# A change to a kernel

A Trainium2 kernel in raw Bass. Each change is traced through the code before it is run; then its result is given, and at the end why.

## The inputs

The reference program's inputs, by name, type and shape:

~~~text
x: float32 [8, 128, 512]
ctx_4096: float32 [8, 128, 512]
L0_attn_Wqk_w: float32 [128, 512]
L0_attn_Wqk_b: float32 [128]
L0_attn_Wv_w: float32 [64, 512]
L0_attn_Wv_b: float32 [64]
L0_attn_Wo_w: float32 [512, 64]
L0_attn_Wo_b: float32 [512]
L0_ffn_W: float32 [512, 512]
L0_ffn_b: float32 [512]
L0_ffn_A: float32 [64, 512]
L0_ffn_B: float32 [512, 64]
L0_ffn_gate_w: float32 [4, 512]
L0_ffn_gate_b: float32 [4]
L1_attn_codes_attn: int32 [4, 512, 512]
L1_attn_scales_attn: float32 [4, 512, 8]
L1_attn_codes_gu: int32 [2, 1792, 512]
L1_attn_scales_gu: float32 [2, 1792, 8]
L1_attn_codes_down: int32 [512, 1792]
L1_attn_scales_down: float32 [512, 28]
L1_attn_lora_A_h: float32 [6, 16, 512]
L1_attn_lora_A_down: float32 [16, 1792]
L1_attn_lora_B_attn: float32 [4, 512, 16]
L1_attn_lora_B_gu: float32 [2, 1792, 16]
L1_attn_lora_B_down: float32 [512, 16]
L1_xattn_Wq: float32 [512, 512]
L1_xattn_bq: float32 [512]
L1_xattn_Wk: float32 [512, 512]
L1_xattn_bk: float32 [512]
L1_ffn_gate_t: int32 [1792, 512]
L1_ffn_up_t: int32 [1792, 512]
L1_ffn_down_t: int32 [512, 1792]
L1_ffn_gate_s: float32 [1792]
L1_ffn_up_s: float32 [1792]
L1_ffn_down_s: float32 [512]
~~~

## The kernel

This version passes the check below. Parts that the changes do not touch are left out, as marked.

~~~python
from contextlib import ExitStack
import numpy as np
import concourse.bass as bass
from concourse import mybir
F32 = mybir.dt.float32
F32R = mybir.dt.float32r
I32 = mybir.dt.int32
ALU = mybir.AluOpType
ACT = mybir.ActivationFunctionType
AX = mybir.AxisListType
P = 128
NT = 8
# ... lines 13 to 17 left out
HEADS, HD = 8, 8
HA = HEADS * HD
HR = HA + HEADS
# ... lines 21 to 74 left out
def plan(phase, t):
    if t >= len(PLAN[phase]):
        return []
    first = PLAN_END[phase] - sum(PLAN[phase][t:])
    return list(range(first, first + PLAN[phase][t]))
AF0 = 1
def decoder_kernel(nc, i, out):
    kq_dram = nc.dram_tensor("kq", (P, KD, T), F32, kind="Internal").ap()
    beta_dram = nc.dram_tensor("beta", (1, T), F32, kind="Internal").ap()
    ctx = ExitStack()
    with ctx:
        def sb(name, shape, dt=F32):
            return ctx.enter_context(nc.sbuf_tensor(name, shape, dt))
        def sem(name):
            return ctx.enter_context(nc.semaphore(name))
        x = sb("x", [P, NT, D])
        xh = sb("xh", [P, KD, T], F32R)
        xl = sb("xl", [P, KD, T], F32R)
        line = sb("line", [P, 8, CH])
        codes = sb("codes", [P, RING, CH], I32)
        scales = sb("scales", [P, RING, CH])
        wst = sb("wst", [P, CH])
        wh = sb("wh", [P, 2, 2 * CH], F32R)
        wl = sb("wl", [P, 2, 2 * CH], F32R)
        b_gu = sb("b_gu", [3 * RG, 2, 2 * P])
        b_st = sb("b_st", [3 * RG, 2, 2 * P], F32R)
        ah = sb("ah", [P, KD, 3 * RG], F32R)
        al = sb("al", [P, KD, 3 * RG], F32R)
        th = sb("th", [3 * RG, T], F32R)
        ff_s = sb("ff_s", [P, 2, 2])
        arena = sb("arena", [P, NF * T])
        fold = sb("fold", [P, NF, D])
        rbuf = sb("rbuf", [P, 2, D])
        ident = sb("ident", [P, P])
        st = sb("st", [P, 2, 6])
# ... lines 110 to 115 stand in the diff
        lmT = sb("lmT", [P, 2, P])
        probT = lmT
        prob = sb("prob", [P, 2, P])
        s_qkv = sb("s_qkv", [P, 3 * KD * NB])
        qk_b = sb("qk_b", [HA, 2])
        k_bm = sb("k_bm", [HA, HEADS])
        head_m = sb("head_m", [HR, HEADS])
        head_s = sb("head_s", [HR, HA])
        v_b = sb("v_b", [P, HEADS * HD])
        g_b = sb("g_b", [P, NR])
        q_b = sb("q_b", [P, KD])
        k_b = sb("k_b", [P, KD])
        wb = sb("wb", [P, 2 * KD + 1])
        ones = sb("ones", [1, P])
        ds = sb("ds", [P, D])
        lora_r = ds[0:O_ROW + R1, :]
        kq_s = ds[:, :].rearrange("p (e t) -> p e t", e=KD)
        beta_s = b_gu[0:1, 0, 0:P]
        hT = arena[:, :].rearrange("p (f t) -> p f t", f=NF)
        def carve(memory, start, n):
            return memory[:, start:start + n], start + n
        at = 0
        wsum, at = carve(arena, at, KD * D)
        woT, at = carve(arena, at, KD * D)
        shared, at = carve(arena, at, KD * D)
        xT_at = at
        xT, at = carve(arena, at, KD * T)
        wo0, at = carve(arena, at, D)
        agT, at = carve(arena, at, KD * (RMAX + NR))
        bT0, at = carve(arena, at, D)
        ctxT_r, at = carve(arena, at, 2 * D)
        bT_d, at = carve(arena, at, D)
        a_d, at = carve(arena, at, DT * P)
        q_a, at = carve(arena, at, 2 * P)
        rec, at = carve(arena, at, 2 * P)
        assert at <= NF * T
        qkvT = shared[:, 0:KD * 3 * HA].rearrange("p (j c) -> p j c", j=KD)
        wsum, woT, shared, xT, agT = (m.rearrange("p (j c) -> p j c", j=KD) for m in (wsum, woT, shared, xT, agT))
        w0T = mT = wq1 = shared
        q_a, rec = (m.rearrange("p (s t) -> p s t", s=2) for m in (q_a, rec))
# ... lines 156 to 159 left out
        kqT, at = carve(arena, 0, KD * T)
        beta, at = carve(arena, at, T)
        assert at <= xT_at
        ctx1, at = carve(arena, xT_at + KD * T, NT * D)
# ... lines 164 to 168 left out
        at = 0
        attT, at = carve(fold_flat, at, 2 * P)
        mz, at = carve(fold_flat, at, P)
        kx, at = carve(fold_flat, at, 2 * HEADS * P)
        pT, at = carve(fold_flat, at, 2 * HEADS * P)
        vx, at = carve(fold_flat, at, 2 * HEADS * (HR + HD))
        attT, kx, pT, vx = (attT.rearrange("p (s t) -> p s t", s=2), kx.rearrange("p (s h t) -> p s h t", s=2, h=HEADS),
                            pT.rearrange("p (s h t) -> p s h t", s=2, h=HEADS), vx.rearrange("p (s c) -> p s c", s=2))
        v_own = vx.rearrange("p s (h c) -> p s h c", h=HEADS)[:, :, :, 0:HD]
        v_ones = vx[:, :, 0:HEADS * (HR + 1)].rearrange("p s (h c) -> p s h c", h=HEADS)[:, :, :, HA]
        KQ_F0, CTX_SLOT = NF - 6, NF - 2
        assert at <= CTX_SLOT * D
        kq_w = fold[:, KQ_F0:KQ_F0 + KD, :]
        ctx_r = fold[:, CTX_SLOT:NF, :]
        aT_gu = rbuf[:, 1, 0:KD * 3 * RG].rearrange("p (j c) -> p j c", j=KD)
        bank = [ctx.enter_context(nc.psum_tensor(f"bank{n}", [P, 512], F32)) for n in range(2)]
        heads_ps = ctx.enter_context(nc.psum_tensor("bank2345", [P, 4, 512], F32))
        bank += [heads_ps[:, n, :] for n in range(4)]
        bank += [ctx.enter_context(nc.psum_tensor(f"bank{n}", [P, 512], F32)) for n in (6, 7)]
        def gate_bank(s, tg):
            return bank[4 * s + tg][:, :]
        def up_bank(s, tg):
            return bank[4 * s + TG + tg][:, :]
        def x_small(b, n):
            return small[:, b % 2, 4 * (b // 2 % 2) + n:4 * (b // 2 % 2) + n + 1]
        in_x = [sem(f"in_x{n}") for n in range(4)]
        in_qk, in_bias, in_xn, in_wo0 = sem("in_qk"), sem("in_bias"), sem("in_xn"), sem("in_wo0")
        in_ffn0, in_lora, in_agu = sem("in_ffn0"), sem("in_lora"), sem("in_agu")
        in_ctx = [sem(f"in_ctx{n}") for n in range(2)]
        in_codes = [sem(f"in_codes{n}") for n in range(RING)]
        in_gu = [sem(f"in_gu{n}") for n in range(2)]
        in_ctx1, in_kq, in_wk, in_wq, in_ds = sem("in_xctx"), sem("in_kq"), sem("in_wk"), sem("in_wq"), sem("in_ds")
        in_tgu = [sem(f"in_tgu{n}") for n in range(2)]
        in_ts = [sem(f"in_ts{n}") for n in range(2)]
        in_tdn = sem("in_tdn")
        consts = sem("consts")
        ident_ready = sem("ident_ready")
        dve_step = sem("dve_step")
        pool_step = sem("pool_step")
        lines_drawn, joined, scaled = sem("lines_drawn"), sem("joined"), sem("scaled")
        hi_ready, w_ready = sem("hi_ready"), sem("w_ready")
        b_hi, b_ready = sem("b_hi"), sem("b_ready")
        a_hi, a_ready, t_ps, t_hi, t_ready = sem("a_hi"), sem("a_ready"), sem("t_ps"), sem("t_hi"), sem("t_ready")
        fold_ready, fold_kept = sem("fold_ready"), sem("fold_kept")
        ln_stats, ln_rstd, ln_sum, ln_done = sem("ln_stats"), sem("ln_rstd"), sem("ln_sum"), sem("ln_done")
# ... lines 214 to 220 stand in the diff
        gate_ps, up_ps, sil_ready, h_ready = (sem(n) for n in ("gate_ps", "up_ps", "sil_ready", "h_ready"))
        dn_hi, dn_ready, hu_used, d_ps = sem("dn_hi"), sem("dn_ready"), sem("hu_used"), sem("d_ps")
        kw_ps, kw_ready, kq_ps, kq_ready, kq_out = (sem(n) for n in ("kw_ps", "kw_ready", "kq_ps", "kq_ready", "kq_out"))
        x_ps, x_max, x_exp, xpT_ps, xpT_ready, xo_ps = (sem(n) for n in ("x_ps", "x_max", "x_exp", "xpT_ps", "xpT_ready", "xo_ps"))
        t_cast, t_gate_ps, t_up_ps, t_sil, t_h = (sem(n) for n in ("t_cast", "t_gate_ps", "t_up_ps", "t_sil", "t_h"))
        t_dhi, t_dlo, t_used, t_d_ps = (sem(n) for n in ("t_dhi", "t_dlo", "t_used", "t_d_ps"))
        out_done = sem("out_done")
        pool_seen, sp_seen = sem("pool_seen"), sem("sp_seen")
        block = ctx.enter_context(nc.Block())
        def chunk_dmas(c):
            return 1 if c < C_O else 3
        def codes_landed(eng, c):
            eng.wait_ge(in_codes[c % RING], 16 * sum(chunk_dmas(n) for n in range(c % RING, c + 1, RING)))
        def gu_slot(s):
            return (C_GU + 2 * s) % RING
        @block.sync
        def _(sp):
            sp.dma_start(qkvT, i["qkvT"]).then_inc(in_qk, 16)
            for n in range(4):
                sp.dma_start(xT[:, :, 2 * n * P:2 * (n + 1) * P], i["xT"][:, :, 2 * n * P:2 * (n + 1) * P]).then_inc(in_x[n], 16)
                if n == 0:
                    sp.dma_start(qk_b[:, :], i["qk_b"]).then_inc(in_bias, 16)
                    sp.dma_start(head_m[:, :], i["head_m"]).then_inc(in_bias, 16)
                    sp.dma_start(head_s[:, :], i["head_s"]).then_inc(in_bias, 16)
                    sp.dma_start(v_b[:, :], i["v_b"].partition_broadcast(P)).then_inc(in_bias, 16)
                    sp.dma_start(g_b[:, :], i["g_b"].partition_broadcast(P)).then_inc(in_bias, 16)
                    sp.dma_start(s_qkv[:, :], i["s_qkv"]).then_inc(in_bias, 16)
                    sp.dma_start(q_b[:, :], i["q_b"]).then_inc(in_bias, 16)
                    sp.dma_start(k_b[:, :], i["k_b"]).then_inc(in_bias, 16)
                    for c in range(RING):
                        sp.dma_start(codes[:, c, :], i["c_qkv"][c]).then_inc(in_codes[c], 16)
            sp.dma_start(x[:, :, :], i["x"]).then_inc(in_xn, 16)
            sp.dma_start(wo0[0:65, :], i["wo0"]).then_inc(in_wo0, 16)
            sp.dma_start(aT_gu, i["aT_gu"]).then_inc(in_agu, 16)
# ... lines 255 to 279 left out
            for c in range(RING, PLAN_END[0] + RING):
                load_chunk(c)
                if c == PLAN_END[0]:
                    sp.wait_ge(qkv_ps, NT)
# ... lines 284 to 288 left out
            sp.wait_ge(o_ps, NT)
# ... lines 290 to 347 left out
        def _(pe):
# ... lines 349 to 352 left out
            def qkv(b):
                if b == 0:
                    pe.wait_ge(in_qk, 16)
                if b % 2 == 0:
                    pe.wait_ge(in_x[b // 2], 16)
                if b >= 1:
                    pe.wait_ge(qk_ready, b)
                    pe.wait_ge(v_ready, b)
                t = slice(b * P, (b + 1) * P)
                for n in range(2):
                    for k in range(KD):
                        pe.matmul(bank[0][0:HA, n * P:(n + 1) * P], qkvT[:, k, n * HA:(n + 1) * HA], xT[:, k, t],
                                  start=(k == 0), stop=(k == KD - 1))
                for k in range(KD):
                    last = pe.matmul(bank[0][:, 2 * P:2 * P + HA], xT[:, k, t], qkvT[:, k, 2 * HA:3 * HA], start=(k == 0), stop=(k == KD - 1))
                last.then_inc(qkv_ps, 1)
            def scores(b):
                pe.wait_ge(qk_ready, b + 1)
                if b >= 2:
                    pe.wait_ge(p_ready, b - 1)
                for n in range(2):
                    last = pe.matmul(bank[2 + 2 * (b % 2) + n][:, :], q_a[0:HA, b % 2, :],
                                     kx[0:HA, b % 2, 4 * n:4 * n + 4, :].rearrange("p h t -> p (h t)"), start=True, stop=True)
                last.then_inc(s_ps, 1)
            def max_rows(b):
                pe.wait_ge(max_ready, b + 1)
                if b >= 2:
                    pe.wait_ge(ln_sum, b - 1)
                pe.transpose(bank[7][0:HR, 0:P], mz[:, 0:HR], ident[:, :]).then_inc(max_ps, 1)
            def scores_T(b):
                pe.wait_ge(aug_ready, b + 1)
                for h in range(HEADS):
                    last = pe.matmul(bank[2 + 2 * (b % 2) + h // 4][:, h % 4 * P:(h % 4 + 1) * P], kx[0:HR, b % 2, h, :], q_a[0:HR, b % 2, :],
                                     start=True, stop=True)
                last.then_inc(sT_ps, 1)
            def heads_out(b):
                pe.wait_ge(p_ready, b + 1)
                pe.wait_ge(v_ready, b + 1)
                if b >= 1:
                    pe.wait_ge(att_ready, b)
                for h in range(HEADS):
                    last = pe.matmul(bank[1][0:HR, 0:P], vx[:, b % 2, h * HR:(h + 1) * HR], pT[:, b % 2, h, :],
                                     start=(h == 0), stop=(h == HEADS - 1))
                last.then_inc(pv_ps, 1)
            def spread_sums(b):
                pe.wait_ge(rec_ready, b + 1)
                pe.matmul(bank[1][0:HA, P:2 * P], head_s[HA:HR, :], rec[HA:HR, b % 2, :], start=True, stop=True).then_inc(rb_ps, 1)
            def o_proj(b):
                pe.wait_ge(att_ready, b + 1)
                if b == 0:
                    pe.wait_ge(in_wo0, 16)
                pe.matmul(bank[7][:, :], attT[0:HA + 1, b % 2, :], wo0[0:HA + 1, :], start=True, stop=True).then_inc(o_ps, 1)
            def x_T(layer, b):
                pe.wait_ge(ln_done, layer * NT + b + 1)
                if layer or b:
                    pe.wait_ge(xt_ready, layer * NT + b)
                transpose_tile(b, x[:, b, :], bank[6])
            def key_weights(c):
                if c == 0:
                    pe.wait_ge(p_ready, NT)
                    pe.wait_ge(in_wk, 16 * KD)
                    pe.wait_ge(in_wq, 16)
                for d in range(KD):
                    last = pe.matmul(bank[2 + c][:, :], wk1[d][:, c * P:(c + 1) * P], wq1[:, d, :], start=(d == 0), stop=(d == KD - 1))
                last.then_inc(kw_ps, 1)
            def key_biases():
                for n in range(2 * KD):
                    e = slice(n % KD * P, (n % KD + 1) * P)
                    for d in range(KD):
                        lhs, rhs = (wq1[:, d, e], k_b) if n < KD else (wk1[d][:, e], q_b)
                        pe.matmul(bank[0][:, n:n + 1], lhs, rhs[:, d:d + 1], start=(d == 0), stop=(d == KD - 1))
                for d in range(KD):
# ... lines 425 to 454 stand in the diff
                if b >= 2:
                    pe.wait_ge(sim_exp, b - 1)
                for k in range(KD):
                    last = pe.matmul(bank[2 + b % 2][:, 0:P], xT[:, k, b * P:(b + 1) * P], ctxT_r[:, b % 2, k, :],
                                     start=(k == 0), stop=(k == KD - 1))
                last.then_inc(sim_ps, 1)
            def context(b):
                pe.wait_ge(sim_p, b + 1)
                if b >= 2:
                    pe.wait_ge(ln_sum, NT + b - 1)
                pe.matmul(bank[4 + b % 2][:, :], prob[:, b % 2, :], ctx_r[:, b % 2, :], start=True, stop=True).then_inc(cx_ps, 1)
            def keys(b):
                if b >= 2:
                    pe.wait_ge(kq_ready, b - 1)
                for e in range(KD):
                    for c in range(KD):
                        pe.matmul(bank[b % 2][:, e * P:(e + 1) * P], kq_w[:, c, e * P:(e + 1) * P], ctxT_r[:, b % 2, c, :],
                                  start=(c == 0), stop=(c == KD - 1))
            def key_bias(b):
                if b >= 1:
                    pe.wait_ge(kq_ready, b)
                for c in range(KD):
                    last = pe.matmul(bank[7][0:1, 0:P], wb[:, KD + c:KD + c + 1], ctxT_r[:, b % 2, c, :], start=(c == 0), stop=(c == KD - 1))
                last.then_inc(kq_ps, 1)
            pe.wait_ge(kw_ready, KD + 1)
            sims(0)
            for t in range(NT + 2):
                if 1 <= t <= NT:
                    context(t - 1)
                if t < NT:
                    keys(t)
                if t + 1 < NT:
                    sims(t + 1)
                if t >= 2:
                    x_T(1, t - 2)
# ... lines 490 to 524 left out
            for t in range(NT + 2):
# ... lines 526 to 531 left out
                if t >= 2:
                    x_T(2, t - 2)
# ... lines 534 to 666 left out
                            pe.matmul(dst, wh[:, s, c:c + P], xh[:, k, cols], start=(k == 0), stop=False)
                            last = pe.matmul(dst, wh[:, s, c:c + P], xl[:, k, cols], start=False, stop=(k == KD - 1))
                        last.then_inc(done, 1)
            pe.wait_ge(ln_sum, 5 * NT)
            pe.wait_ge(xl_ready, 2 * NT)
            with pe.Fori(0, NF // 2) as n:
                for s in range(2):
                    t_gu_tile(s, 2 * n + s)
            pe.wait_ge(t_h, 2 * NF + 4)
            down(t_dlo, ((xh, wh), (xl, wh)), t_used, t_d_ps)
        @block.scalar
        def _(act):
            def lines(c, slot):
                for line_n, freed in DRAWN:
                    if not (isinstance(c, int) and c == 0):
                        act.wait_ge(joined, DQ * (c - 1) + freed)
                    a, b = LINES[line_n]
                    nc.scalar.activation(line[:, line_n, :], codes[:, slot, :], ACT.Copy, bias=b, scale=a).then_inc(lines_drawn, 1)
            def early_lines(c):
                codes_landed(act, c)
                lines(c, c % RING)
            def gu_lines(s, n, half):
                act.wait_ge(in_gu[s], 64 * (n + 1))
                lines(C_GU + 4 * n + 2 * s + half, gu_slot(s) + half)
            def x_T_out(m, n=6, dst=xT, there=xt_ps, done=xt_ready):
                act.wait_ge(there, m + 1)
                b = m % NT
                nc.scalar.activation(dst[:, :, b * P:(b + 1) * P], bank[n][:, :].rearrange("p (k t) -> p k t", k=KD),
                                     ACT.Copy).then_inc(done, 1)
            def norm_tail(m):
                act.wait_ge(ln_rstd, m + 1)
                nc.scalar.activation(x[:, m % NT, :], rbuf[:, m % 2, :], ACT.Identity, bias=rstd[:, m % 2, 2:3],
                                     scale=rstd[:, m % 2, 1:2]).then_inc(ln_done, 1)
            def key_weights_out(c):
# ... lines 701 to 707 stand in the diff
                    act.wait_ge(sT_ps, b - 1)
                nc.scalar.activation(q_a[0:HA, b % 2, :], bank[0][0:HA, 0:P], ACT.Identity, bias=qk_b[:, 0:1])
                for h in range(HEADS):
# ... lines 711 to 732 stand in the diff
                        key_weights_out(c)
                        early_lines(after + 1)
                        if c == 0:
                            norm_tail(NT - 1)
                    key_weights_out(KD - 1)
                    act.wait_ge(kw_ps, KD + 1)
                    nc.scalar.activation(wb[:, 0:2 * KD], bank[0][:, 0:2 * KD], ACT.Copy)
                    nc.scalar.activation(wb[0:1, 2 * KD:2 * KD + 1], bank[0][0:1, 2 * KD:2 * KD + 1], ACT.Copy).then_inc(kw_ready, 1)
                if t == 0:
                    act.wait_ge(in_agu, 16)
                    nc.scalar.activation(ah[:, :, :], aT_gu, ACT.Copy).then_inc(a_hi, 1)
            def sims_exp(b):
                act.wait_ge(sim_max, b + 1)
                if b >= 2:
                    act.wait_ge(cx_ps, b - 1)
                nc.scalar.activation(prob[:, b % 2, :], bank[2 + b % 2][:, 0:P], ACT.Exp, bias=small[:, b % 2, 0:1],
                                     scale=float(P) ** -0.5, accum_out=small[:, b % 2, 1:2]).then_inc(sim_exp, 1)
            sims_exp(0)
            for t in range(NT + 2):
                for c in plan(2, t):
                    early_lines(c + 1)
                if 1 <= t <= NT:
                    norm_tail(NT + t - 1)
                if t >= 2:
                    x_T_out(NT + t - 2)
                if t + 1 < NT:
                    sims_exp(t + 1)
                if t < NT:
                    act.wait_ge(kq_ps, t + 1)
                    if t >= 1:
                        act.wait_ge(kq_out, 32 * t)
                    for e in range(KD):
                        nc.scalar.activation(kq_s[:, e, :], bank[t % 2][:, e * P:(e + 1) * P], ACT.Identity, bias=wb[:, e:e + 1])
                    nc.scalar.activation(beta_s, bank[7][0:1, 0:P], ACT.Identity, bias=wb[0:1, 2 * KD:2 * KD + 1]).then_inc(kq_ready, 1)
            for t in range(NT + 2):
                if 1 <= t <= NT:
# ... lines 769 to 771 left out
                    nc.scalar.activation(lmT[0:RMAX, (t - 1) % 2, :], bank[7][0:RMAX, 0:P], ACT.Copy).then_inc(lmT_ready, 1)
                if t >= 2:
                    norm_tail(2 * NT + t - 2)
                for c in plan(3, t):
                    early_lines(c + 1)
                if t >= 2:
                    x_T_out(2 * NT + t - 2)
            def gu_hi(s, chunk, half):
                act.wait_ge(scaled, chunk + 1)
                nc.scalar.activation(wh[:, s, half * CH:(half + 1) * CH], wst[:, :], ACT.Copy).then_inc(hi_ready, 1)
            def gu_lora_hi(s):
                nc.scalar.activation(b_st[:, s, :], b_gu[:, s, :], ACT.Copy).then_inc(b_hi, 1)
            for c in plan(4, 0):
                if c + 1 < C_GU:
                    early_lines(c + 1)
            gu_lines(0, 0, 0)
            for c in range(KD):
                act.wait_ge(m_ps, c + 1)
                nc.scalar.activation(mT[:, c, :], bank[2 + c][:, :], ACT.Copy, scale=1.0 / 3.0).then_inc(m_ready, 1)
# ... lines 791 to 799 left out
            for tg in range(TG):
                act.wait_ge(t_ps, tg + 1)
                nc.scalar.activation(th[:, tg * 512:(tg + 1) * 512], bank[2 + tg][0:3 * RG, :], ACT.Copy).then_inc(t_hi, 1)
            def silu_table():
                nc.scalar.activation(small[0:1, 1, 31:32], minus_half[0:1, :], ACT.Silu)
# ... lines 805 to 825 left out
            def hidden_hi(half, s, j, done):
                cols = slice(half * 512, (half + 1) * 512)
                nc.scalar.activation(xh[:, s, cols], hT[:, bass.ds(j, 1), cols].rearrange("p o t -> p (o t)"), ACT.Copy).then_inc(done, 1)
# ... lines 829 to 840 left out
            def dn_hi_parts(half, s, j):
                hidden_hi(half, s, j, dn_hi)
                nc.scalar.activation(wh[:, s, 0:D], fold[:, bass.ds(j, 1), :].rearrange("p o c -> p (o c)"), ACT.Copy).then_inc(dn_hi, 1)
# ... lines 844 to 846 left out
            for t in range(NT + 3):
                if t < NT:
                    x_T_out(t, t % 2, xT, x2_ps, x2_ready)
                if 1 <= t <= NT:
# ... lines 851 to 853 left out
                    nc.scalar.activation(probT[:, (t - 1) % 2, :], bank[4][:, 0:P], ACT.Copy).then_inc(xpT_ready, 1)
                if t >= 3:
                    x_T_out(4 * NT + t - 3, 7, xh)
                if t < NT:
# ... lines 858 to 860 left out
                    nc.scalar.activation(prob[:, t % 2, :], bank[2 + t % 2][:, 0:P], ACT.Exp, bias=x_small(t, 0),
                                         scale=float(D) ** -0.5, accum_out=x_small(t, 1)).then_inc(x_exp, 1)
            def t_gu_cast(s, n, free):
                act.wait_ge(in_tgu[s], 16 * (n + 1))
                if free is not None:
                    act.wait_ge(t_up_ps, free)
                nc.scalar.activation(wh[:, s, :], codes[:, 2 * s:2 * s + 2, :].rearrange("p s c -> p (s c)"), ACT.Copy).then_inc(t_cast, 1)
            def t_silu(s, n):
                j = 2 * n + s
                act.wait_ge(in_ts[s], 16 * (n + 1))
                for tg in range(TG):
                    act.wait_ge(t_gate_ps, 2 * j + tg + 1)
                    nc.scalar.activation(hT[:, bass.ds(j, 1), tg * 512:(tg + 1) * 512].rearrange("p o t -> p (o t)"),
                                         gate_bank(s, tg), ACT.Silu, scale=ff_s[:, s, 0:1]).then_inc(t_sil, 1)
            t_gu_cast(0, 0, None)
            t_gu_cast(1, 0, None)
            silu_table()
            with act.Fori(0, NF // 2 - 1) as n:
                t_silu(0, n)
                t_gu_cast(0, n + 1, 4 * n + 2)
                t_silu(1, n)
                t_gu_cast(1, n + 1, 4 * n + 4)
            for s in range(2):
                t_silu(s, NF // 2 - 1)
            def t_dn_parts(half, s, j):
                nc.scalar.activation(wh[:, s, 0:D], t_dn[:, bass.ds(j, 1), :].rearrange("p o c -> p (o c)"), ACT.Copy)
                hidden_hi(half, s, j, t_dhi)
            act.wait_ge(t_up_ps, 2 * NF)
            act.wait_ge(t_h, 2 * NF + 4)
            act.wait_ge(in_tdn, 16)
            down_parts(t_used, t_d_ps, t_dn_parts)
        @block.gpsimd
        def _(pool):
            steps = [0]
            def link(ins):
                steps[0] += 1
                ins.then_inc(pool_step, 1)
                pool.wait_ge(pool_step, steps[0])
# ... lines 899 to 905 stand in the diff
                last = nc.gpsimd.tensor_tensor(rstd[:, m % 2, 1:2], rstd[:, m % 2, 0:1], minus_half[:, :], ALU.pow)
                if m < 3 * NT:
# ... lines 908 to 914 stand in the diff
            steps = [0]
            def link(ins):
                steps[0] += 1
                ins.then_inc(dve_step, 1)
                dve.wait_ge(dve_step, steps[0])
            def f32(m):
                return m.bitcast(F32)
            def join(c, before_last=None):
                def L(n):
                    return line[:, n, :]
                drawn, base = len(DRAWN) * c, DQ * c
                dve.wait_ge(lines_drawn, drawn + 3)
                nc.vector.tensor_tensor(L(1), L(0), L(1), ALU.min).then_inc(joined, 1)
                dve.wait_ge(lines_drawn, drawn + 4)
                nc.vector.tensor_tensor(L(5), L(4), L(5), ALU.max).then_inc(joined, 1)
                dve.wait_ge(lines_drawn, drawn + 5)
                dve.wait_ge(joined, base + 1)
                nc.vector.tensor_tensor(L(2), L(1), L(2), ALU.min).then_inc(joined, 1)
                dve.wait_ge(lines_drawn, drawn + 6)
                dve.wait_ge(joined, base + 2)
                nc.vector.tensor_tensor(L(6), L(5), L(6), ALU.max).then_inc(joined, 1)
                dve.wait_ge(lines_drawn, drawn + 7)
                dve.wait_ge(joined, base + 3)
                nc.vector.scalar_tensor_tensor(L(3), L(2), 0.0, L(3), ALU.min, ALU.min).then_inc(joined, 1)
                dve.wait_ge(lines_drawn, drawn + 8)
                dve.wait_ge(joined, base + 4)
                nc.vector.tensor_tensor(L(7), L(6), L(7), ALU.max).then_inc(joined, 1)
                if before_last is not None:
                    before_last()
                dve.wait_ge(joined, base + 6)
                nc.vector.scalar_tensor_tensor(wst[:, :], L(7), 0.0, L(3), ALU.max, ALU.add).then_inc(joined, 1)
                dve.wait_ge(joined, base + 7)
            def attention_chunk(c):
                join(c)
# ... lines 949 to 955 left out
                if c >= KD:
                    dve.wait_ge(scaled, c + 1)
                    link(nc.vector.tensor_tensor(dst, dst, wst[:, :], ALU.add))
            def down_chunk(c):
                join(c)
                nc.vector.tensor_tensor(fold[:, c - C_DN, :], wst[:, :], scales[:, c % RING, :], ALU.mult).then_inc(scaled, 1)
            def chunk(c):
                if c < C_DN:
                    attention_chunk(c)
                else:
                    down_chunk(c)
            def ln_head(m, add):
                b, s = m % NT, m % 2
                if m >= 2:
                    dve.wait_ge(ln_done, m - 1)
                add(rbuf[:, s, :], x[:, b, :])
                dve.wait_ge(ln_sum, m + 1)
                link(nc.vector.bn_stats(st[:, s, :], rbuf[:, s, :]))
                nc.vector.bn_aggr(mv[:, s, :], st[:, s, :]).then_inc(ln_stats, 1)
            def plus(n):
                return lambda r, xb: nc.vector.tensor_tensor(r, xb, bank[n][:, :], ALU.add).then_inc(ln_sum, 1)
            def x_low(m, n=6):
                dve.wait_ge(xt_ready, m + 1)
                cols = slice(m % NT * P, (m % NT + 1) * P)
                nc.vector.tensor_tensor(xl[:, :, cols], bank[n][:, :].rearrange("p (k t) -> p k t", k=KD),
                                        f32(xh[:, :, cols]), ALU.subtract).then_inc(xl_ready, 1)
            nc.vector.memset(attT[HA:HA + 1, :, :], 1.0)
            nc.vector.memset(lmT[RMAX:RMAX + 1, :, :], 1.0)
            nc.vector.memset(mz[:, :], 0.0)
            nc.vector.memset(ones[:, :], 1.0)
            link(nc.vector.memset(vx[:, :, :], 0.0))
            nc.vector.memset(v_ones, 1.0)
            dve.wait_ge(in_bias, 16 * 8)
            nc.vector.tensor_scalar(k_bm[:, :], head_m[0:HA, :], qk_b[:, 1:2], None, ALU.mult).then_inc(consts, 1)
            for n in range(2):
                nc.vector.tensor_copy(kx[HA:HR, n, :, :], head_m[HA:HR, :].unsqueeze(2).to_broadcast([HEADS, HEADS, P]))
            nc.vector.sem_inc(h_ready, 4)
            nc.vector.sem_inc(up_ps, 2)
            nc.vector.sem_inc(b_ready, 2)
# ... lines 995 to 1001 stand in the diff
                                        v_b[:, :].rearrange("p (h e) -> p h e", h=HEADS), ALU.add).then_inc(v_ready, 1)
            def row_max(b):
                dve.wait_ge(s_ps, b + 1)
                s = b % 2
                link(nc.vector.tensor_reduce(small[:, s, 0:HEADS].rearrange("p (n h) -> p n h", n=2),
                                             heads_ps[:, 2 * s:2 * s + 2, :].rearrange("p n (h k) -> p n h k", h=4), AX.X, ALU.max))
                if b >= 1:
                    dve.wait_ge(max_ps, b)
                nc.vector.tensor_scalar(mz[:, HA:HR], small[:, s, 0:HEADS], -1.0, None, ALU.mult).then_inc(max_ready, 1)
            def augment(b):
                dve.wait_ge(max_ps, b + 1)
# ... lines 1013 to 1048 stand in the diff
                    nc.vector.tensor_tensor(al[:, :, :], aT_gu, f32(ah[:, :, :]), ALU.subtract).then_inc(a_ready, 1)
            for t in range(NT + 1):
                if t < NT:
                    s = t % 2
                    dve.wait_ge(sim_ps, t + 1)
                    link(nc.vector.tensor_reduce(small[:, s, 2:3], bank[2 + s][:, 0:P], AX.X, ALU.max))
                    nc.vector.tensor_scalar(small[:, s, 0:1], small[:, s, 2:3], -float(P) ** -0.5, None, ALU.mult).then_inc(sim_max, 1)
                if t >= 1:
                    dve.wait_ge(cx_ps, t)
                    ln_head(NT + t - 1, plus(4 + (t - 1) % 2))
                if t < NT:
                    dve.wait_ge(sim_exp, t + 1)
                    link(nc.vector.reciprocal(small[:, s, 3:4], small[:, s, 1:2]))
                    nc.vector.tensor_scalar(prob[:, s, :], prob[:, s, :], small[:, s, 3:4], None, ALU.mult).then_inc(sim_p, 1)
                for c in plan(2, t):
                    chunk(c)
            def choose(b):
                s = b % 2
                ps = bank[s]
                g = gate_v[:, s, :]
                dve.wait_ge(ag_ps, b + 1)
                link(nc.vector.tensor_tensor(g[:, 0:4], ps[:, RMAX:RMAX + NR], g_b[:, :], ALU.add))
                nc.vector.tensor_tensor(g[:, 4:5], g[:, 0:1], g[:, 1:2], ALU.max)
                link(nc.vector.tensor_tensor(g[:, 5:6], g[:, 2:3], g[:, 3:4], ALU.max))
                nc.vector.tensor_tensor(g[:, 6:7], g[:, 1:2], g[:, 5:6], ALU.max)
                link(nc.vector.tensor_tensor(g[:, 7:8], g[:, 4:5], g[:, 2:3], ALU.max))
                nc.vector.tensor_tensor(g[:, 8:9], g[:, 6:7], g[:, 0:1], ALU.is_gt)
                nc.vector.tensor_tensor(g[:, 9:10], g[:, 5:6], g[:, 4:5], ALU.is_gt)
                link(nc.vector.tensor_tensor(g[:, 10:11], g[:, 3:4], g[:, 7:8], ALU.is_gt))
                if b >= 2:
                    dve.wait_ge(lm_ps, b - 1)
                nc.vector.tensor_copy(lm[:, s, 0:RANKS[0]], ps[:, 0:RANKS[0]])
                for n in range(1, NR):
                    last = nc.vector.tensor_scalar(lm[:, s, RANKS[n - 1]:RANKS[n]], ps[:, RANKS[n - 1]:RANKS[n]],
# ... lines 1083 to 1090 left out
            for t in range(NT + 1):
# ... lines 1092 to 1095 left out
                for c in plan(3, t):
                    chunk(c)
# ... lines 1098 to 1127 left out
            for c in plan(4, 0):
# ... lines 1129 to 1178 left out
            def stats_of(m):
# ... lines 1180 to 1182 left out
                link(nc.vector.bn_stats(st[:, s, :], x[:, b, :]))
                nc.vector.bn_aggr(mv[:, s, :], st[:, s, :]).then_inc(ln_stats, 1)
            def norm_of(m):
                b, s = m % NT, m % 2
                dve.wait_ge(ln_rstd, m + 1)
# ... lines 1188 to 1219 left out
            def x_max_of(b):
                s = b % 2
                dve.wait_ge(x_ps, b + 1)
                link(nc.vector.tensor_reduce(x_small(b, 2), bank[2 + s][:, 0:P], AX.X, ALU.max))
# ... lines 1224 to 1233 left out
            for t in range(2, NT + 3):
                if t < NT:
                    x_max_of(t)
                if t - 2 < NT:
# ... lines 1238 to 1240 left out
                    link(nc.vector.reciprocal(x_small(b, 3), x_small(b, 1)))
# ... lines 1242 to 1259 left out
            def last_first(b):
# ... lines 1261 to 1263 left out
                link(nc.vector.tensor_tensor(rbuf[:, b % 2, :], bank[b][:, :], ds[:, :], ALU.mult))
# ... lines 1265 to 1274 left out
def layout(a):
# ... lines 1276 to 1280 left out
    wqk = f["L0_attn_Wqk_w"].reshape(HA, 2, D)
    qkv = np.concatenate([wqk[:, 0], wqk[:, 1], f["L0_attn_Wv_w"]])
    heads = np.arange(HEADS)
    head_m = np.concatenate([np.repeat(heads, HD), heads])[:, None] == heads
    head_s = np.zeros((HR, HA), np.float32)
    head_s[HA:] = (heads[:, None] == np.repeat(heads, HD)) * HA ** -0.5
# ... lines 1287 to 1304 left out
    return {
        "x": rows(x2), "xT": rows(c(x2.T)), "ctx": rows(ctx2), "ctxT": rows(c(ctx2.T)),
        "qkvT": rows(c(qkv.T)), "qk_b": f["L0_attn_Wqk_b"].reshape(HA, 2), "v_b": f["L0_attn_Wv_b"][None],
# ... lines 1308 to 1336 left out
~~~

## The check

Each version is built for the chip and then run in the instruction-level simulator with its race detector on. The run must end, and the outputs must be finite and agree with the reference within bounds. A version can fail by a data race, a semaphore race, a deadlock, NaN or inf, wrong values, a read of memory that it has not written, or a refusal by the build. The simulator fills memory that was never written with NaN and refuses most reads of bytes that still belong to an earlier tile.

## Change 1, to the kernel above

~~~diff
--- before.py
+++ after.py
@@ -110,6 +110,7 @@
         mv = sb("mv", [P, 2, 2])
         rstd = sb("rstd", [P, 2, 3])
         minus_half = sb("minus_half", [P, 1])
+        minus_one = sb("minus_one", [P, P])
         small = sb("small", [P, 2, 32])
         gate_v = sb("gate_v", [P, 2, 16])
         lm = sb("lm", [P, 2, RMAX])
@@ -214,7 +215,7 @@
         xt_ps, xt_ready, xl_ready, x2_ps, x2_ready = (sem(n) for n in ("xt_ps", "xt_ready", "xl_ready", "x2_ps", "x2_ready"))
         qkv_ps, qk_ready, v_ready = sem("qkv_ps"), sem("qk_ready"), sem("v_ready")
         s_ps, max_ready, max_ps, aug_ready, sT_ps, p_ready = (sem(n) for n in ("s_ps", "max_ready", "max_ps", "aug_ready", "sT_ps", "p_ready"))
-        pv_ps, rec_ready, rb_ps, att_ready, o_ps = (sem(n) for n in ("pv_ps", "rec_ready", "rb_ps", "att_ready", "o_ps"))
+        pv_ps, sums_ready, rec_ready, rb_ps, att_ready, o_ps = (sem(n) for n in ("pv_ps", "sums_ready", "rec_ready", "rb_ps", "att_ready", "o_ps"))
         sim_ps, sim_max, sim_exp, sim_p, cx_ps = (sem(n) for n in ("sim_ps", "sim_max", "sim_exp", "sim_p", "cx_ps"))
         ag_ps, lm_ready, lm_ps, lmT_ready, f0_ps = (sem(n) for n in ("ag_ps", "lm_ready", "lm_ps", "lmT_ready", "f0_ps"))
         af_ps, af_added, m_ps, m_ready, x1_ps, x1_ready, x1_sum = (sem(n) for n in ("af_ps", "af_added", "m_ps", "m_ready", "x1_ps", "x1_ready", "x1_sum"))
@@ -425,30 +426,29 @@
                     last = pe.matmul(bank[0][0:1, 2 * KD:2 * KD + 1], q_b[:, d:d + 1], k_b[:, d:d + 1], start=(d == 0), stop=(d == KD - 1))
                 last.then_inc(kw_ps, 1)
             pe.wait_ge(ident_ready, 1)
-            qkv(0)
-            for t in range(NT + 2):
-                if t < NT:
-                    scores(t)
-                if t >= 2:
-                    x_T(0, t - 2)
-                if t + 1 < NT:
-                    qkv(t + 1)
-                if t < NT:
-                    max_rows(t)
+            for t in range(-2, NT + 2):
+                if 0 <= t < NT:
+                    scores_T(t)
                 if 1 <= t <= NT:
                     spread_sums(t - 1)
                 if t == NT:
                     key_weights(0)
-                if t < NT:
-                    scores_T(t)
+                if 0 <= t + 1 < NT:
+                    scores(t + 1)
+                if t >= 2:
+                    x_T(0, t - 2)
+                if t + 2 < NT:
+                    qkv(t + 2)
                 if 1 <= t <= NT:
                     o_proj(t - 1)
                 if t == NT:
                     for c in range(1, KD):
                         key_weights(c)
                     key_biases()
-                if t < NT:
+                if 0 <= t < NT:
                     heads_out(t)
+                if 0 <= t + 1 < NT:
+                    max_rows(t + 1)
             def sims(b):
                 pe.wait_ge(xt_ready, b + 1)
                 pe.wait_ge(in_ctx[b % 2], 32 * (b // 2 + 1))
@@ -701,7 +701,7 @@
                 act.wait_ge(kw_ps, c + 1)
                 nc.scalar.activation(kq_w[:, c, :], bank[2 + c][:, :], ACT.Copy).then_inc(kw_ready, 1)
             def qk_out(b):
-                act.wait_ge(v_ready, b + 1)
+                act.wait_ge(qkv_ps, b + 1)
                 if b == 0:
                     act.wait_ge(consts, 1)
                 if b >= 2:
@@ -711,22 +711,35 @@
                     last = nc.scalar.activation(kx[0:HA, b % 2, h, :], bank[0][0:HA, P:2 * P], ACT.Identity,
                                                 bias=k_bm[:, h:h + 1], scale=head_m[0:HA, h:h + 1])
                 last.then_inc(qk_ready, 1)
+            def heads_exp(b):
+                act.wait_ge(sT_ps, b + 1)
+                if b >= 2:
+                    act.wait_ge(pv_ps, b - 1)
+                nc.scalar.activation(pT[:, b % 2, :, :].rearrange("p h t -> p (h t)"),
+                                     heads_ps[:, 2 * (b % 2):2 * (b % 2) + 2, :].rearrange("p n c -> p (n c)"), ACT.Exp).then_inc(p_ready, 1)
+            def sums_out(b):
+                act.wait_ge(pv_ps, b + 1)
+                if b >= 2:
+                    act.wait_ge(o_ps, b - 1)
+                nc.scalar.activation(attT[0:HA, b % 2, :], bank[1][0:HA, 0:P], ACT.Copy)
+                nc.scalar.activation(rec[HA:HR, b % 2, :], bank[1][HA:HR, 0:P], ACT.Copy).then_inc(sums_ready, 1)
             qk_out(0)
             early_lines(0)
+            qk_out(1)
             for t in range(NT + 2):
+                if t < NT:
+                    heads_exp(t)
                 if t >= 2:
                     x_T_out(t - 2)
-                if t + 1 < NT:
-                    qk_out(t + 1)
-                if t < NT:
-                    act.wait_ge(sT_ps, t + 1)
-                    if t >= 2:
-                        act.wait_ge(pv_ps, t - 1)
-                    nc.scalar.activation(pT[:, t % 2, :, :].rearrange("p h t -> p (h t)"),
-                                         heads_ps[:, 2 * (t % 2):2 * (t % 2) + 2, :].rearrange("p n c -> p (n c)"), ACT.Exp).then_inc(p_ready, 1)
+                for c in plan(0, t)[:1]:
+                    early_lines(c + 1)
+                if t + 2 < NT:
+                    qk_out(t + 2)
+                if t < NT:
+                    sums_out(t)
                     if t >= 1:
                         norm_tail(t - 1)
-                for c in plan(0, t):
+                for c in plan(0, t)[1:]:
                     early_lines(c + 1)
                 if t == NT:
                     for c, after in enumerate(plan(1, 0)):
@@ -899,7 +912,8 @@
             link(nc.gpsimd.memset(ident[:, :], 0.0))
             nc.gpsimd.affine_select(out=ident[:, :], in_=ident[:, :], compare_op=ALU.not_equal, fill=1.0, base=0,
                                     pattern=[[-1, P]], channel_multiplier=1).then_inc(ident_ready, 1)
-            link(nc.gpsimd.memset(minus_half[:, :], -0.5))
+            nc.gpsimd.memset(minus_half[:, :], -0.5)
+            link(nc.gpsimd.memset(minus_one[:, :], -1.0))
             def rstd_of(m):
                 pool.wait_ge(ln_stats, m + 1)
                 link(nc.gpsimd.tensor_scalar(rstd[:, m % 2, 0:1], mv[:, m % 2, 1:2], LN_EPS, None, ALU.add))
@@ -908,7 +922,19 @@
                     link(last)
                     last = nc.gpsimd.tensor_scalar(rstd[:, m % 2, 2:3], mv[:, m % 2, 0:1], rstd[:, m % 2, 1:2], -1.0, ALU.mult, ALU.mult)
                 last.then_inc(ln_rstd, 1)
-            for m in range(6 * NT):
+            def invert_sums(b):
+                pool.wait_ge(sums_ready, b + 1)
+                if b >= 1:
+                    pool.wait_ge(ln_rstd, b)
+                r = rec[HA:HR, b % 2, :]
+                nc.gpsimd.tensor_tensor(r, r, minus_one[HA:HR, :], ALU.pow).then_inc(rec_ready, 1)
+            for b in range(NT):
+                if b >= 1:
+                    pool.wait_ge(rec_ready, b)
+                    rstd_of(b - 1)
+                invert_sums(b)
+            pool.wait_ge(rec_ready, NT)
+            for m in range(NT - 1, 6 * NT):
                 rstd_of(m)
         @block.vector
         def _(dve):
@@ -995,7 +1021,7 @@
             nc.vector.sem_inc(t_h, 4)
             nc.vector.sem_inc(t_cast, 2)
             def v_out(b):
-                dve.wait_ge(qkv_ps, b + 1)
+                dve.wait_ge(qk_ready, b + 1)
                 if b >= 2:
                     dve.wait_ge(pv_ps, b - 1)
                 nc.vector.tensor_tensor(v_own[:, b % 2, :, :], bank[0][:, 2 * P:2 * P + HA].rearrange("p (h e) -> p h e", h=HEADS),
@@ -1013,36 +1039,28 @@
                 if b >= 2:
                     dve.wait_ge(sT_ps, b - 1)
                 nc.vector.tensor_copy(q_a[HA:HR, b % 2, :], bank[7][HA:HR, 0:P]).then_inc(aug_ready, 1)
-            def invert_sums(b):
-                dve.wait_ge(pv_ps, b + 1)
-                if b >= 2:
-                    dve.wait_ge(o_ps, b - 1)
-                nc.vector.tensor_copy(attT[0:HA, b % 2, :], bank[1][0:HA, 0:P])
-                nc.vector.reciprocal(rec[HA:HR, b % 2, :], bank[1][HA:HR, 0:P]).then_inc(rec_ready, 1)
             def normalise_heads(b):
                 dve.wait_ge(rb_ps, b + 1)
-                dve.wait_ge(rec_ready, b + 1)
+                dve.wait_ge(sums_ready, b + 1)
                 nc.vector.tensor_tensor(attT[0:HA, b % 2, :], attT[0:HA, b % 2, :], bank[1][0:HA, P:2 * P], ALU.mult).then_inc(att_ready, 1)
-            v_out(0)
-            for t in range(NT + 1):
-                if t >= 1:
-                    invert_sums(t - 1)
-                if t < NT:
-                    row_max(t)
-                if t + 1 < NT:
-                    v_out(t + 1)
-                if t < NT:
-                    augment(t)
+            for t in range(-2, NT + 1):
+                chunks = plan(1, 0) if t == NT else plan(0, t) if t >= 0 else []
+                for c in chunks[:1]:
+                    chunk(c)
                 if t >= 1:
                     normalise_heads(t - 1)
-                for c in plan(0, t)[:1] if t < NT else plan(1, 0)[:1]:
-                    chunk(c)
+                if 0 <= t + 1 < NT:
+                    row_max(t + 1)
                 if t >= 1:
                     dve.wait_ge(o_ps, t)
                     if t == 1:
                         dve.wait_ge(in_xn, 16)
                     ln_head(t - 1, plus(7))
-                for c in plan(0, t)[1:] if t < NT else plan(1, 0)[1:]:
+                if t + 2 < NT:
+                    v_out(t + 2)
+                if 0 <= t + 1 < NT:
+                    augment(t + 1)
+                for c in chunks[1:]:
                     chunk(c)
                 if t == 0:
                     dve.wait_ge(a_hi, 1)
~~~

### Trace

1. Hunks in diff order.
 - SBUF: new `minus_one` [128,128] fp32, 512 bytes per partition.
 - Semaphores: new `sums_ready`.
 - PE: the first loop runs `range(-2, NT + 2)`. `scores`, `qkv` and `max_rows` move ahead (t+1, t+2, t+1), and `scores_T` goes to the top.
 - ACT: `qk_out` waits `qkv_ps` instead of `v_ready`. `heads_exp` is split out. New `sums_out` copies bank 1 into `attT` and `rec`. Drawing is split around `qk_out`.
 - Pool: `minus_half` loses its link, `minus_one` gets one, and `invert_sums` is interleaved with `rstd_of`.
 - DVE: `v_out` waits `qk_ready`, `invert_sums` is gone, and the loop is reordered from t=-2.

2. Bank 0: can ACT and DVE now read it at once? PE `qkv(b)` increments `qkv_ps` to b+1. ACT `qk_out(b)` reads q and k and increments `qk_ready` on its last activation. DVE `v_out(b)` waits `qk_ready` b+1, then reads columns 256 to 319. `qkv(b+1)` waits both `qk_ready` and `v_ready` at b+1. The chain is PE, ACT, DVE, PE, so the order is only swapped. The Trainium skill names ACT against DVE in one bank as a collision; `dve.wait_ge(qk_ready, b + 1)` prevents it.

3. SBUF written by `qk_out(b)`: `q_a[0:64, b%2]` and `kx[0:64, b%2]`. The wait on `sT_ps` b-1 means `scores_T(b-2)` is complete, and `scores(b-2)` precedes it on PE. `v_out(b)` still waits `pv_ps` b-1 before rewriting `vx`. `consts` still guards the first trip's bias operands.

4. Bank 1. The new reader is ACT `sums_out(b)`, after `pv_ps` b+1. `spread_sums(b)` writes columns 128 to 255 after `rec_ready` b+1, which Pool raises after `sums_ready` b+1, so both ACT reads are over. `normalise_heads(b)` reads after `rb_ps` b+1. `heads_out(b+1)` waits `att_ready` b+1. No two engines meet there. Each accumulation group is also closed before the next `start`.

5. The removed DVE `invert_sums` held waits on `pv_ps` b+1 and `o_ps` b-1; both are in `sums_out`. Slot reuse at b=2: `o_ps` 1 means `o_proj(0)` has read `attT[.,0]`, and `spread_sums(0)`, earlier on PE, has read `rec[.,0]`. `normalise_heads` waits `sums_ready` b+1. The increment sits on the second of two ACT copies; ACT is strict FIFO with in-order work, and `qk_out` signals its earlier `q_a` write likewise. `attT` row 64 is a DVE memset outside 0:64.

6. Pool operands. `r` is `rec[64:72, b%2, :]`, [8,128], and `minus_one[64:72, :]` has the same shape and start partition. All are SBUF, as Pool needs; PSUM is read by ACT. `pow` in a Pool `tensor_tensor` already exists in `rstd_of`. The value x^-1 equals the old reciprocal.

7. Is the unlinked `minus_half` memset a race? The following `minus_one` memset is linked. The Trainium skill says each Q7 core starts instruction N+1 after finishing its share of N, and that completion needs all eight cores. Both memsets cover all 128 partitions, so the second's completion implies the first's, and later readers use the same partitions.

8. Pool order: invert(0); wait `rec_ready` 1; rstd(0); invert(1), after `ln_rstd` 1; and so on to rstd(6), invert(7). Then `rec_ready` 8 and rstd from m=7. Every m occurs once, 0 to 47. Could rstd(0) block invert(1)? rstd(0) needs DVE `ln_head(0)` in trip 1, which needs `o_proj(0)`, hence only `rec_ready` 1. No cycle.

9. Bank 7 under the new order. PE trip t has `o_proj(t-1)`, then `max_rows(t+1)`, which waits `ln_sum` t, that is `ln_head(t-1)` done. `o_proj(t-1)` overwrites the transpose of `max_rows(t)`; `scores_T(t)` at the top of the trip already waited `aug_ready` t+1. At t=8 no `max_rows` comes between `o_proj(6)` and `o_proj(7)`. Is `ln_head(6)` finished? `att_ready` 8 comes from `normalise_heads(7)` in DVE trip 8, after `ln_head(6)` in trip 7 with its `ln_sum` wait. Safe.

10. Banks 2 to 5. `scores(t+1)` uses the opposite parity from `heads_exp(t)` and waits `p_ready` t. `scores_T(b)` follows `row_max(b)` through `aug_ready`. `row_max(t+1)` waits `max_ps` t+1 before rewriting `mz`.

11. Deadlock, first trips.
 - PE: qkv(0); scores(0), qkv(1), max_rows(0); scores_T(0).
 - ACT: qk_out(0), early_lines(0), qk_out(1), heads_exp(0).
 - DVE: v_out(0); row_max(0), v_out(1), augment(0); then the first chunk.
 - qkv(1) needs `v_ready` 1, available. qk_out(1) needs `qkv_ps` 2. scores_T(0) needs `aug_ready` 1. All progress.

12. Middle trip t=4. DVE's first chunk needs lines drawn by ACT in trip 3. PE scores_T(4) needs augment(4), DVE trip 3; spread_sums(3) needs sums_out(3), ACT trip 3; scores(5) needs qk_out(5), ACT trip 3; x_T(0,2) needs norm_tail(2), ACT trip 3; qkv(6) needs v_out(5), DVE trip 3. ACT then draws against the first chunk's joins, runs qk_out(6) from qkv(6), and sums_out(4) from heads_out(4). DVE v_out(6) needs `pv_ps` 5 from heads_out(4), which needs heads_exp(4) and normalise_heads(3), both earlier. augment(5) needs max_rows(5), after heads_out(4). No backward edge.

13. Last trip t=8. DVE's first phase-1 chunk needs lines from ACT trip 7. PE runs spread_sums(7), key_weights(0), x_T(0,6), o_proj(7). ACT does x_T_out(6), key_weights_out(0), drawing, then norm_tail(7), which needs o_proj(7) and rstd(7). All reachable. `kq_w` may lie over `vx`, but heads_out(7) precedes key_weights(0) on PE. The `wk1` placement and its load waits are left out.

14. Does `a_hi` at t=0 block? ACT reaches it after `sums_out(0)` and the remaining draws; DVE runs the matching chunks before waiting on it. `aT_gu` in `rbuf[:,1]` is overwritten only by `ln_head(1)`, trip 2.

15. Space: constants such as RING and CH are left out, so no total can be formed; growth is 512 bytes. One more semaphore is minor.

16. Weighing: no fault found. The riskiest new access is ACT reading bank 1 beside PE and DVE; `pool.wait_ge(sums_ready, b + 1)` ahead of `rec_ready` closes it, with `att_ready` guarding the next `heads_out`. The residue is the unseen space total and the unseen chunk loads. The forecast is that the version passes.

Verdict before the run: it passes the check (chance of passing: 87 in 100).

### Result

The version passed the check.

## Why change 1 passed

A near version failed with a data race:

~~~text
RaceCondition: Serialization hazard (Pool instruction with Q7 core 4 reading SBUF partitions 64-79 then Pool instruction with Q7 core 0 reading SBUF partitions 64-79): the earlier instruction is Pool instruction #13 and engine Pool is only synchronized with Pool instructions through #12 when the current instruction issues; two Q7 cores both reading, or both writing, the same 16 SBUF partitions at the same time can corrupt data and hang the Pool engine (seen on trn2 hardware). Make the Pool engine wait for the earlier instruction's completion before it issues the current one.
Earlier instruction:
[cut]
~~~

From that version to this one:

~~~diff
--- before.py
+++ after.py
@@ -925,10 +925,14 @@
             def invert_sums(b):
                 pool.wait_ge(sums_ready, b + 1)
+                if b >= 1:
+                    pool.wait_ge(ln_rstd, b)
                 r = rec[HA:HR, b % 2, :]
                 nc.gpsimd.tensor_tensor(r, r, minus_one[HA:HR, :], ALU.pow).then_inc(rec_ready, 1)
             for b in range(NT):
                 if b >= 1:
+                    pool.wait_ge(rec_ready, b)
                     rstd_of(b - 1)
                 invert_sums(b)
+            pool.wait_ge(rec_ready, NT)
             for m in range(NT - 1, 6 * NT):
                 rstd_of(m)
~~~

The risk sits on the Pool queue. `invert_sums` works on `rec[HA:HR, ...]` and `minus_one[HA:HR, :]`, which start at partition 64, so by the settled core map core 0 serves partitions 64-79. `rstd_of` works on operands starting at partition 0, where core 4 serves 64-79. Two cores therefore touch the same 16 partitions in neighbouring Pool instructions.

The deciding rule is in the message: two cores both reading, or both writing, the same 16 partitions at once can corrupt data and hang the engine. The GPSIMD page adds that consecutive Pool instructions are not a barrier between cores.

The last instruction of `rstd_of` for m < 3 * NT, the `tensor_scalar` into `rstd[:, m % 2, 2:3]`, has no `link`; it only raises `ln_rstd`. The near version issued `invert_sums(b)` after it with a wait on `sums_ready` alone, which does not cover that instruction. The message's order, core 4 first and core 0 second, fits that pair (likely; the listing is cut). `pool.wait_ge(ln_rstd, b)` closes it: the b-th increment is that of `rstd_of(b - 1)`.

The other direction is held by `pool.wait_ge(rec_ready, b)` and, before m = 7, `pool.wait_ge(rec_ready, NT)`. There `ln_stats` already follows `rec_ready` through `spread_sums`, `o_proj` and `ln_head`; no version without only those two waits is shown.

On a chip. No chip run of this version is shown, and a pass in the simulator leaves that open.

The trace in hindsight. The forecast was right, but the trace did not raise the real risk. Step 6 noted that both operands start at partition 64 without asking which core serves them. Step 7 used the core rule only for two memsets that start at partition 0. Step 8 listed the order, "invert(1), after `ln_rstd` 1", and tested it only for a cycle. Step 16 named bank 1 as the riskiest access instead.



The pass settles, for the simulator, the doubts on space, chunk loads and `wk1` placement, which steps 13, 15 and 16 left to unprinted lines.

To carry over. When work moves to Pool on operands that start at another partition than the neighbouring Pool instructions, count the cores from each start partition and check that a completion wait separates instructions whose different cores touch the same 16 partitions, even when both only read.
